# A change to a kernel

A Trainium2 kernel in raw Bass. Each change is traced through the code before it is run; then its result is given, and at the end why.

## The inputs

From the reference program:

~~~python
kernel_name = 'mk_metaformer_d1_conv_nhwc512_r4_04e763'
~~~

The reference program's inputs, by name, type and shape:

~~~text
x: float32 [4, 32, 49, 128]
L0_conv_Wq: float32 [128, 128]
L0_conv_Wk: float32 [128, 128]
L0_conv_Wv: float32 [128, 128]
L0_conv_Wp: float32 [128, 128]
L0_conv_bp: float32 [128]
L0_conv_wq: float32 []
L0_conv_wk: float32 []
L0_conv_wv: float32 []
L0_conv_wa: float32 []
L0_conv_wp: float32 []
L0_ffn_Wg: float32 [128, 8]
L0_ffn_W1: float32 [8, 128, 512]
L0_ffn_b1: float32 [8, 512]
L0_ffn_W2: float32 [8, 512, 128]
L0_ffn_b2: float32 [8, 128]
~~~

## The kernel

This version passes the check below. Parts that the changes do not touch are left out, as marked.

~~~python
from contextlib import ExitStack
import concourse.bass as bass
from concourse import mybir
ALU = mybir.AluOpType
ACT = mybir.ActivationFunctionType
AX = mybir.AxisListType
F32 = mybir.dt.float32
BF16 = mybir.dt.bfloat16
F32R = mybir.dt.float32r
I32 = mybir.dt.int32
F16 = mybir.dt.float16
class Steps:
    def __init__(self, engine, semaphore):
        self.engine, self.semaphore, self.base, self.count = engine, semaphore, 0, 0
# ... lines 15 to 20 left out
def metaformer_block(nc, x, Wq, Wk, Wv, Wp, bp, lif_w, Wg, W1, b1, W2, b2, out):
    T, B, N, C = x.shape
    TB = T * B
    E, _, HID = W1.shape
    HB = HID // 128
    HEADS = 8
    D = C // HEADS
# ... lines 28 to 30 left out
    TOK = TB * N
    TILES = TOK // 128
    R = 7
    G = TILES // R
    SB = 8
    BLOCKS = TB // SB
    BC = SB * N
    LAG = 3
# ... lines 39 to 41 left out
    W = R * 128
    GATE_CUTS = [0, 7, 15, 23, 30, 36, 39, 42, 45, TILES]
    GR = max(b - a for a, b in zip(GATE_CUTS, GATE_CUTS[1:]))
    BT = BLOCKS // T
    CHOOSE_FROM = 11
    SHARE1_AT = 10
# ... lines 48 to 50 left out
    ROWS = 256
    SENDING = 5
    HALVES = ROWS // 128
    CAP = TOK + ROWS
    PIECES = 2 * TOK // ROWS + E - 1
    PIECES += -PIECES % 4
    PAYLOAD = C + 2
    SKIPPED = 2.0 ** 20
    COUNTS = -(-TOK // ROWS)
    assert 2 * TOK % ROWS == 0
# ... lines 61 to 66 stand in the diff
    GATES = len(GATED)
    def tiles(phase, g):
        return GATED[g] if phase else (R * g, R * g + R)
# ... lines 70 to 74 left out
    def sent_until(g):
        return 16 * 2 * sum(GATED[i][1] - GATED[i][0] for i in range(g % SENDING, g, SENDING))
# ... lines 77 to 79 left out
    norm2_slot = {g: norm2_block(g) + LAG + 1 for g in range(GATES)}
    END = max(norm2_slot.values()) + 2
    share1_slot = {}
# ... lines 83 to 88 stand in the diff
        return [g for g in range(GATES) if norm2_slot[g] + behind == slot]
# ... lines 90 to 108 left out
    norm_rank = {x: i for i, x in enumerate(norm_order)}
    item_rank, ring = {}, {}
    for s in range(-1, END):
# ... lines 112 to 117 stand in the diff
            return ctx.enter_context(nc.sbuf_tensor(name, shape, dt))
# ... lines 119 to 125 stand in the diff
        spikes = [sb(f"spikes{i}", [128, 3, SB, NPAD], BF16) for i in range(2)]
        H_all = sb("H_all", [128, 3, 4, SB, N])
        H = [H_all[:, i] for i in range(3)]
# ... lines 129 to 136 left out
        VY = sb("VY", [128, BT, BC])
# ... lines 138 to 141 left out
        identf = sb("identf", [128, 128])
# ... lines 143 to 160 left out
        W2_s = sb("W2_s", [128, E, HB, C])
        b1r = sb("b1r", [E * HB, 128])
        b1c = sb("b1c", [128, E * HB])
        b2b = sb("b2b", [128, E, C])
        rank = sb("rank", [128, E])
        score = sb("score", [128, TILES, 2])
        XG = [sb(f"XG{i}", [128, GR, PAYLOAD]) for i in range(SENDING)]
        w1_high = [sb(f"w1_high{i}", [128, HID], F32R) for i in range(2)]
        w1_low = [sb(f"w1_low{i}", [128, HID], F32R) for i in range(2)]
        rows_high = [sb(f"rows_high{i}", [128, ROWS], F32R) for i in range(2)]
        rows_low = [sb(f"rows_low{i}", [128, ROWS], F32R) for i in range(2)]
        pad_rows = sb("pad_rows", [128, HALVES, PAYLOAD])
# ... lines 173 to 178 left out
        before = sb("before", [128, 128], BF16)
        all_ones = sb("all_ones", [128, 128], BF16)
        filled = sb("filled", [128, E])
        place = [sb(f"place{i}", [128, 2, GR], I32) for i in range(SENDING)]
        upto = sb("upto", [128, E, E])
        region = sb("region", [128, E])
        counts_at = sb("counts_at", [128, COUNTS])
        piece_no = sb("piece_no", [128, PIECES])
        count1 = sb("count1", [128, 5, E])
        piece_rank = sb("piece_rank", [128, PIECES])
        piece_f = sb("piece_f", [128, 2, PIECES])
        piece_expert = sb("piece_expert", [128, PIECES], I32)
        piece_start = sb("piece_start", [128, PIECES], I32)
        region_end = sb("region_end", [128, E], I32)
        rows_in = [sb(f"rows_in{i}", [128, HALVES, PAYLOAD]) for i in range(DEEP)]
# ... lines 194 to 211 stand in the diff
        by_token = nc.dram_tensor("by_token", (2 * TOK, C), F32, kind="Internal").ap()
# ... lines 213 to 215 left out
        ffn_in = sem("ffn_in")
        w1_in = sem("w1_in")
# ... lines 218 to 223 left out
        w_turned = sem("w_turned")
# ... lines 225 to 230 left out
        token_ready = sem("token_ready")
        xn_ready = sem("xn_ready")
        xt_turned = sem("xt_turned")
        ring_done = sem("ring_done")
        ring_copied = sem("ring_copied")
# ... lines 236 to 241 left out
        y_copied = sem("y_copied")
# ... lines 243 to 248 left out
        osp_ready = sem("osp_ready")
        osp_turned = sem("osp_turned")
        res_added = sem("res_added")
# ... lines 252 to 257 stand in the diff
        share1_ready = sem("share1_ready")
# ... lines 259 to 262 left out
        first_ready = sem("first_ready")
        filled_ready = sem("filled_ready")
        ranked = sem("ranked")
        place_ready = sem("place_ready")
        scattered = [sem(f"scattered{i}") for i in range(SENDING)]
        region_ready = sem("region_ready")
        pieces_ready = sem("pieces_ready")
        padded = sem("padded")
        piece_in = [sem(f"piece_in{i}") for i in range(DEEP)]
        piece_read = sem("piece_read")
        piece_turned = sem("piece_turned")
        piece_copied = sem("piece_copied")
        w1_set = sem("w1_set")
        w2_set = sem("w2_set")
        up_done = sem("up_done")
        gelu_done = sem("gelu_done")
        down_done = sem("down_done")
        rows_ready = sem("rows_ready")
        rows_taken = sem("rows_taken")
        rows_sent = [sem(f"rows_sent{i}") for i in range(DEEP)]
# ... lines 283 to 288 left out
        def _(sp):
# ... lines 290 to 302 left out
            sp.wait_ge(rows_padded, 16)
            def reshape_y(i):
                block = y_rows[i * YROWS:i * YROWS + YROWS, :]
                sp.wait_ge(y_copied, i + 1)
                with nc.allow_non_contiguous_dma(reason="a channel's tokens of one image"):
                    sp.dma_start(block[0:BC, :].rearrange("r c -> (r c)").rearrange("(b c n) -> c b n", b=SB, n=N),
                                 y_cols[i % 2][:]).then_inc(y_out[i % 2], 16)
                sp.wait_ge(y_out[i % 2], 16 * (i // 2 + 1))
# ... lines 311 to 338 stand in the diff
            for g in range(G):
                sp.dma_start(shares[g], by_token_v[:, R * g:R * g + R]).then_inc(shares_in[g], 16)
            for g in range(G):
                sp.wait_ge(out_ready, g + 1)
                sp.dma_start(out_v[:, R * g:R * g + R, :], X[:, R * g:R * g + R, :]).then_inc(stored, 16)
            sp.wait_ge(stored, 16 * G)
        @block.gpsimd
        def _(pool):
# ... lines 347 to 376 left out
            pool.memset(chosen[:], 0.0).then_inc(consts, 1)
# ... lines 378 to 398 stand in the diff
                pool.sem_inc(rows_taken, 1)
                for a in range(HALVES):
# ... lines 401 to 406 stand in the diff
            with nc.allow_non_contiguous_dma(reason="a column of biases"):
                for i, w in enumerate((Wq, Wk, Wv, Wp)):
# ... lines 409 to 419 left out
            def normalise(phase, g):
# ... lines 421 to 423 left out
                elif g >= SENDING:
                    act.wait_ge(scattered[g % SENDING], sent_until(g))
                k0, k1 = tiles(phase, g)
                for n in range(k0, k1):
                    dst = XG[g % SENDING][:, n - k0, 0:C] if phase else XN[:, n - k0, :]
                    m = nc.scalar.activation(dst, X[:, n, :], ACT.Identity, scale=ln[:, phase, 5, n:n + 1],
                                             bias=ln[:, phase, 1, n:n + 1])
                m.then_inc(xn_ready, 1)
            def copy_item(item):
# ... lines 433 to 439 stand in the diff
                                         ACT.Copy).then_inc(ring_copied, 1)
                    return
                slot = b + (LAG if w == 3 else 0)
# ... lines 443 to 469 left out
            def copy_y(i):
# ... lines 471 to 473 left out
                nc.scalar.activation(y_cols[i % 2][:].rearrange("p b n -> p (b n)"), PS[:, Y_BANK, 0:BC],
                                     ACT.Copy, scale=D ** -0.5).then_inc(y_copied, 1)
            def gate_exponents():
# ... lines 477 to 483 stand in the diff
                    act.wait_ge(w_turned, 1)
                    nc.scalar.activation(wT[:].rearrange("p a c -> p (a c)"), PS[:, 0, :],
                                         ACT.Copy).then_inc(w_ready, 1)
# ... lines 487 to 489 left out
                for it in ring[slot][0][:1]:
                    copy_item(it)
                if 1 <= slot <= BLOCKS:
# ... lines 493 to 537 stand in the diff
                for r in range(R):
                    n = R * g + r
                    m = nc.scalar.activation(shares[g][:, r, 1, :], shares[g][:, r, 1, :], ACT.Copy,
# ... lines 541 to 543 left out
        def _(v):
# ... lines 545 to 548 left out
            def chain(ins):
                steps.wait(do(ins))
# ... lines 551 to 559 left out
                    norm_mark["sum"] = do(v.tensor_tensor(l[:, 0, :], s[:, 1, :], s[:, 4, :], ALU.add))
# ... lines 561 to 703 left out
                    gate_mark["place"] = do(v.tensor_tensor(
                        t, small[:, 0:n, :], filled[:].unsqueeze(1).to_broadcast([128, n, E]), ALU.add))
# ... lines 706 to 731 left out
            def gate_stage(slot, point):
                for g in gate_group(slot, 1):
                    rank_rows(g, point)
                for g in range(G):
                    if slot == share1_slot[g] and point == SHARE1_AT:
# ... lines 737 to 742 stand in the diff
                for stage in range(6):
# ... lines 744 to 774 left out
            def split_wp():
# ... lines 776 to 778 left out
                chain(v.tensor_tensor(wres[:, 0, :], WpT, wpT[:, 0, :], ALU.subtract))
                chain(v.tensor_copy(wpT[:, 1, :], wres[:, 0, :]))
# ... lines 781 to 786 stand in the diff
            prepare_states()
            v.wait_ge(consts, NCONST)
# ... lines 789 to 794 stand in the diff
                    h, cur = H[slot % 3], slice(lo, hi)
                    last = ("qkv", 3, slot - LAG, 0) if slot >= LAG else ("qkv", 2, slot, 0)
                    v.wait_ge(ring_copied, item_rank[last] + 1)
# ... lines 798 to 830 left out
                    if slot >= LAG:
# ... lines 832 to 835 left out
                        if slot >= BLOCKS:
                            v.wait_ge(osp_ready, ob + 1)
# ... lines 838 to 843 left out
                    split_wp()
# ... lines 845 to 920 stand in the diff
                rows = X[:, R * g:R * g + R, :]
# ... lines 922 to 927 left out
                v.tensor_tensor(rows, rows, shares[g][:, :, 1, :], ALU.add).then_inc(out_ready, 1)
        @block.tensor
        def _(pe):
# ... lines 931 to 934 left out
            m.then_inc(w_turned, 1)
            pe.matmul(PS[:, GATE_BANK, 0:E], ones[:], Wg_s[:], start=True, stop=True).then_inc(wg_summed, 1)
            pe.wait_ge(w_ready, 1)
# ... lines 938 to 945 stand in the diff
                    k0, k1 = (k - first for k in turn_cuts(w, b)[c])
                    pe.wait_ge(xn_ready, norm_rank[w, b] + 1)
                    for r in range(k0, k1):
                        m = pe.transpose(bank[:, (r - k0) * 128:(r - k0) * 128 + 128], XN[:, r, :], identf[:])
                    m.then_inc(ring_done, 1)
                    if item == last_turn(w, b):
                        pe.wait_ge(ring_done, n + 1)
# ... lines 953 to 987 left out
            def query(i):
                pe.wait_ge(kv_masked, i + 1)
                if i:
                    pe.wait_ge(y_copied, i)
# ... lines 992 to 995 left out
            def turn_out(g):
# ... lines 997 to 1002 stand in the diff
# ... lines 1003 to 1006 left out
            def logits1(g):
                pe.wait_ge(wg_split, 1)
# ... lines 1009 to 1014 stand in the diff
# ... lines 1015 to 1017 left out
                m.then_inc(share1_done, 1)
# ... lines 1019 to 1031 left out
            def count_before(g):
# ... lines 1033 to 1035 left out
                for r in range(n):
# ... lines 1037 to 1042 stand in the diff
                for phase, g in norms(slot):
# ... lines 1044 to 1050 left out
                if 1 <= slot <= BLOCKS:
                    key_value(slot - 1)
# ... lines 1053 to 1105 stand in the diff
_INS = ["x", "L0_conv_Wq", "L0_conv_Wk", "L0_conv_Wv", "L0_conv_Wp", "L0_conv_bp", "lif_w", "L0_ffn_Wg",
# ... lines 1107 to 1124 left out
~~~

## The check

Each version is built for the chip and then run in the instruction-level simulator with its race detector on. The run must end, and the outputs must be finite and agree with the reference within bounds. A version can fail by a data race, a semaphore race, a deadlock, NaN or inf, wrong values, a read of memory that it has not written, or a refusal by the build. The simulator fills memory that was never written with NaN and refuses most reads of bytes that still belong to an earlier tile. The race detector takes semaphore waits and drains, with what follows from them, as order. Queue order serves between TensorE's matmuls and transposes, except in the row-tile case below; on another engine it does not order a compute instruction's write after an earlier compute instruction's read, whatever the distance. It also counts as data races, when nothing orders them, two engines on one PSUM bank and 32-partition quadrant, reads included; two matmuls from different row tiles of one tiling mode into one bank and quadrant; and two Pool instructions in which different Q7 cores both read or both write the same 16 partitions, the cores being counted from each operand's start partition. A wait on an engine's compute instruction covers its earlier compute instructions. Most reads of SBUF or PSUM bytes last written under another tensor's name are refused, padding included.

## Change 1, to the kernel above

~~~diff
--- before.py
+++ after.py
@@ -61,6 +61,20 @@
     AHEAD = 2
     DEEP = 4
     assert PIECES % DEEP == 0
+    EARLY_GATES = 4
+    EARLY = -(-(2 * 128 * GATE_CUTS[EARLY_GATES] - E * (ROWS - 1)) // ROWS)
+    B1_SLOT = 4
+    W1_FROM = 11
+    PAD_AT = 15
+    STEP_AT = {(16, 20): 0, (17, 9): 1, (17, 15): 2, (17, 21): 3, (18, 9): 4, (18, 15): 5, (18, 21): 6,
+               (19, 9): 7, (19, 15): 8, (19, 21): 9}
+    ONE_BANK = 12
+    def turn_bank(j):
+        return 7 if j >= ONE_BANK and j % 2 else 0
+    def down_bank(j):
+        return 6 if j >= ONE_BANK and j % 2 else 1
+    def steps_in(slot):
+        return [k for (at, point), k in STEP_AT.items() if at == slot]
     x_v = x.rearrange("t b n c -> (t b n) c").rearrange("(k p) c -> p k c", p=128)
     out_v = out.rearrange("t b n c -> (t b n) c").rearrange("(k p) c -> p k c", p=128)
     GATED = list(zip(GATE_CUTS[:-1], GATE_CUTS[1:]))
@@ -83,6 +97,7 @@
     for g in range(G):
         share1_slot[g] = min(s for s in range(END) if s > norm1_slot[g] and s not in share1_slot.values()
                              and s not in norm2_slot.values())
+    assert B1_SLOT not in share1_slot.values() and B1_SLOT not in norm2_slot.values()
     assert all(share1_slot[(GATED[g][1] - 1) // R] < norm2_slot[g] for g in range(GATES))
     assert all(norm2_slot[g] < norm2_slot[g + 1] for g in range(GATES - 1))
     def gate_group(slot, behind):
@@ -112,6 +127,11 @@
         ring[s] = ring_items(s)
         for it in ring[s][0] + ring[s][1]:
             item_rank[it] = len(item_rank)
+    RING, KVT_BANK, KV_BANK, Y_BANK, GATE_BANK, OUT_BANK, UP_BANK = 0, 2, 3, 5, 6, 7, 2
+    slot_items = {s: sum(len(ring[i][0] + ring[i][1]) for i in range(-1, s)) for s in range(-1, END)}
+    TAIL_ITEMS = [item_rank[it] for s in range(BLOCKS, END) for it in ring[s][0] + ring[s][1]]
+    def ring_bank(n):
+        return OUT_BANK if n in TAIL_ITEMS else RING + n % 2
     ctx = ExitStack()
     with ctx:
         def sb(name, shape, dt=F32):
@@ -119,7 +139,6 @@
         def sem(name):
             return ctx.enter_context(nc.semaphore(name))
         PS = ctx.enter_context(nc.psum_tensor("PS", [128, 8, 512], F32))
-        RING, KVT_BANK, KV_BANK, Y_BANK, GATE_BANK, OUT_BANK = 0, 2, 3, 5, 6, 7
         X = sb("X", [128, TILES, C])
         XN = sb("XN", [128, R, C])
         xT = sb("xT", [128, TOK])
@@ -194,18 +213,20 @@
         target = [sb(f"target{i}", [128, HALVES], I32) for i in range(DEEP)]
         lneps1 = sb("lneps1", [128, 1])
         lneps2 = sb("lneps2", [128, 1])
-        gelu_first = sb("gelu_first", [128, 1])
+        done256 = sb("done256", [128, E + 1])
+        early_upto = sb("early_upto", [128, E])
         hid = [sb(f"hid{i}", [128, HB, ROWS]) for i in range(2)]
         w2_now = [sb(f"w2_now{i}", [128, HB * C])[:] for i in range(2)]
         rows_out = [osp[:].bitcast(F32)[:, i * ROWS:(i + 1) * ROWS].rearrange("p (a c) -> p a c", a=HALVES)
                     for i in range(DEEP)]
-        spare = VY[:].rearrange("p n b -> p (n b)")
+        spare = xT[:, E * HID:TOK]
         passed = spare[:, 0:2 * PIECES * E].rearrange("p (k j e) -> p k j e", k=2, e=E)
         tally = spare[:, 2 * PIECES * E:2 * PIECES * E + E * COUNTS].rearrange("p (e m) -> p e m", e=E)
-        W1_s = H_all[:].rearrange("p i w s n -> p (i w s n)")[:, 0:E * HID].rearrange("p (e h) -> p e h", e=E)
+        W1_s = xT[:, 0:E * HID].rearrange("p (e h) -> p e h", e=E)
+        spare_h = H_all[:].rearrange("p i w s n -> p (i w s n)")
         y_rows = nc.dram_tensor("y_rows", (BLOCKS * YROWS, C), F16, kind="Internal").ap()
         shares = ([xT[:, i * 2 * W:(i + 1) * 2 * W] for i in range(3)]
-                  + [W1_s.rearrange("p e h -> p (e h)")[:, i * 2 * W:(i + 1) * 2 * W] for i in range(2)]
+                  + [spare_h[:, i * 2 * W:(i + 1) * 2 * W] for i in range(2)]
                   + [W2_s[:].rearrange("p e b c -> p (e b c)")[:, i * 2 * W:(i + 1) * 2 * W] for i in range(2)])
         shares = [a.rearrange("p (n k c) -> p n k c", k=2, c=C) for a in shares]
         by_expert = nc.dram_tensor("by_expert", (E * CAP + ROWS, PAYLOAD), F32, kind="Internal").ap()
@@ -252,6 +273,8 @@
         logits_done = sem("logits_done")
         gate_in = sem("gate_in")
         gate_scaled = sem("gate_scaled")
+        b1_turned = sem("b1_turned")
+        b1_copied = sem("b1_copied")
         wg_summed = sem("wg_summed")
         wg_split = sem("wg_split")
         share1_done = sem("share1_done")
@@ -311,28 +334,46 @@
                 if i >= 2:
                     sp.wait_ge(hy_used, i - 1)
                 sp.dma_start_transpose(y_turned[i % 2][:], block).then_inc(y_back[i % 2], 16)
-            for i in range(BLOCKS):
+            def load_w1(part):
+                last = (E * HID - 1) // BC
+                sp.wait_ge(ring_done, item_rank["qkv", 2, last, 0] + 1)
+                sp.wait_ge(share1_done, (E * HID - 1) // W + 1)
+                sp.dma_start(W1_s[:, 2 * part:2 * part + 2], W1[2 * part:2 * part + 2].rearrange("e c h -> c e h")
+                             ).then_inc(w1_in, 16)
+            def fetch(j):
+                start = sp.value_load(piece_start[0:1, j:j + 1], min_val=0, max_val=E * CAP)
+                sp.wait_ge(piece_read, j + 1)
+                sp.dma_start(rows_in[j % DEEP][:], by_expert[bass.ds(start, ROWS), :]
+                             .rearrange("(p a) c -> p a c", a=HALVES)).then_inc(piece_in[j % DEEP], 16)
+            def scattered_until(groups):
+                for i in range(SENDING):
+                    last = max((g for g in range(groups) if g % SENDING == i), default=None)
+                    if last is not None:
+                        sp.wait_ge(scattered[i], sent_until(last + SENDING))
+            for i in range(BLOCKS - 1):
                 reshape_y(i)
-            sp.wait_ge(osp_ready, BLOCKS)
-            sp.dma_start(W1_s, W1.rearrange("e c h -> c e h")).then_inc(w1_in, 16)
+                if 0 <= i - W1_FROM < 4:
+                    load_w1(i - W1_FROM)
+            sp.wait_ge(pieces_ready, 1)
+            scattered_until(EARLY_GATES)
+            for j in range(DEEP):
+                fetch(j)
+            reshape_y(BLOCKS - 1)
+            for j in range(DEEP, PAD_AT):
+                fetch(j)
             sp.wait_ge(region_ready, 1)
             pad_src = pad_rows[:]
             for e in range(E // 2):
                 end = sp.value_load(region_end[0:1, e:e + 1], min_val=e * CAP, max_val=e * CAP + TOK)
                 sp.dma_start(by_expert[bass.ds(end, ROWS), :].rearrange("(p a) c -> p a c", a=HALVES),
                              pad_src).then_inc(padded, 16)
-            sp.wait_ge(pieces_ready, 1)
-            first_starts = [sp.value_load(piece_start[0:1, j:j + 1], min_val=0, max_val=E * CAP) for j in range(DEEP)]
+            for j in range(PAD_AT, EARLY):
+                fetch(j)
+            sp.wait_ge(pieces_ready, 2)
             sp.wait_ge(padded, 16 * (E + 1))
-            for i in range(SENDING):
-                last = max(g for g in range(GATES) if g % SENDING == i)
-                sp.wait_ge(scattered[i], sent_until(last + SENDING))
-            for j in range(PIECES):
-                start = (first_starts[j] if j < DEEP else
-                         sp.value_load(piece_start[0:1, j:j + 1], min_val=0, max_val=E * CAP))
-                sp.wait_ge(piece_read, j + 1)
-                sp.dma_start(rows_in[j % DEEP][:], by_expert[bass.ds(start, ROWS), :]
-                             .rearrange("(p a) c -> p a c", a=HALVES)).then_inc(piece_in[j % DEEP], 16)
+            scattered_until(GATES)
+            for j in range(EARLY, PIECES):
+                fetch(j)
             for b in range(DEEP):
                 sp.wait_ge(rows_sent[b], 16 * HALVES * (PIECES // DEEP))
             sp.wait_ge(down_done, PIECES + AHEAD)
@@ -378,21 +419,9 @@
             m = steps.mark(pool.memset(pad_rows[:], 0.0))
             steps.wait(m)
             pool.memset(pad_rows[:, :, C:C + 1], SKIPPED).then_inc(consts, 1)
-            def scatter(g):
-                pool.wait_ge(place_ready, 2 * g + 2)
-                pool.wait_ge(first_ready, g + 1)
-                pool.wait_ge(token_ready, g + 1)
-                pool.wait_ge(xn_ready, norm_rank[1, g] + 1)
-                for r in range(GATED[g][1] - GATED[g][0]):
-                    for k in range(2):
-                        pool.indirect_dma_start(by_expert, bass.IndirectOffsetOnAxis(
-                            ap=place[g % SENDING][:, k, r:r + 1], axis=0), XG[g % SENDING][:, r, :], None).then_inc(scattered[g % SENDING], 16)
-            for slot in range(-1, END):
-                for g in gate_group(slot, 1):
-                    scatter(g)
             last_row = pool.alloc_register("last_row")
             pool.reg_mov(last_row, 2 * TOK - 1)
-            for j in range(PIECES):
+            def send(j):
                 b = j % DEEP
                 pool.wait_ge(piece_read, DEEP + j + 1)
                 pool.wait_ge(rows_ready, AHEAD + j + 1)
@@ -401,6 +430,25 @@
                     pool.indirect_dma_start(by_token, bass.IndirectOffsetOnAxis(
                         ap=target[b][:, a:a + 1], axis=0), rows_out[b][:, a, :], None,
                         bounds_check=last_row, oob_is_err=False).then_inc(rows_sent[b], 16)
+            def scatter(g, sent_at={}):
+                pool.wait_ge(place_ready, 2 * g + 2)
+                pool.wait_ge(first_ready, g + 1)
+                pool.wait_ge(token_ready, g + 1)
+                pool.wait_ge(xn_ready, norm_rank[1, g] + 1)
+                for r in range(GATED[g][1] - GATED[g][0]):
+                    for j, at in sent_at.items():
+                        if at == r:
+                            send(j)
+                    for k in range(2):
+                        pool.indirect_dma_start(by_expert, bass.IndirectOffsetOnAxis(
+                            ap=place[g % SENDING][:, k, r:r + 1], axis=0), XG[g % SENDING][:, r, :], None).then_inc(scattered[g % SENDING], 16)
+            for slot in range(-1, END):
+                for g in gate_group(slot, 1):
+                    steps_now = [k - 1 for k in steps_in(slot - 1)[-1:] + steps_in(slot)[:-1] if k]
+                    n = GATED[g][1] - GATED[g][0]
+                    scatter(g, {j: 1 + i * (n - 1) // len(steps_now) for i, j in enumerate(steps_now)})
+            for j in range(max(STEP_AT.values()), PIECES):
+                send(j)
         NCONST = 13
         @block.scalar
         def _(act):
@@ -433,7 +481,7 @@
                 kind, w, b, c = item
                 n = item_rank[item]
                 act.wait_ge(ring_done, n + 1)
-                bank = PS[:, RING + n % 2, :]
+                bank = PS[:, ring_bank(n), :]
                 if kind == "turn":
                     k0, k1 = turn_cuts(w, b)[c]
                     nc.scalar.activation(xT[:, 128 * k0:128 * k1], bank[:, 0:128 * (k1 - k0)],
@@ -477,7 +525,30 @@
                 act.wait_ge(gate_scaled, 2)
                 nc.scalar.activation(below[:], below[:], ACT.Exp).then_inc(gate_exp, 1)
                 nc.scalar.activation(below2[:, 1], below2[:, 0], ACT.Exp).then_inc(gate_exp, 1)
-                nc.scalar.activation(gelu_first[:], lneps1[:], ACT.Gelu)
+            def expert_on_act(j):
+                return act.value_load(piece_expert[0:1, j:j + 1], min_val=0, max_val=E - 1)
+            def gelu(j):
+                b = j % 2
+                e = expert_on_act(j)
+                act.wait_ge(down_done, j + 1)
+                for hb in range(HB):
+                    act.wait_ge(up_done, HB * (j + AHEAD) + hb + 1)
+                    nc.scalar.activation(hid[b][:, hb, :], PS[:, UP_BANK + hb, 0:ROWS], ACT.Gelu,
+                                         bias=b1c[:, bass.ds(e * HB + hb, 1)]).then_inc(gelu_done, 1)
+            def set_w2(j):
+                b = j % 2
+                if j in (0, EARLY):
+                    act.wait_ge(pieces_ready, 2 if j else 1)
+                e = expert_on_act(j)
+                act.wait_ge(down_done, j + 1)
+                nc.scalar.activation(w2_now[b],
+                                     W2_s[:].rearrange("p e b c -> p (e b c)")[:, bass.ds(e * HB * C, HB * C)],
+                                     ACT.Copy).then_inc(w2_set, 1)
+            def piece_on_act(j):
+                if j == 0:
+                    act.wait_ge(b1_copied, 1)
+                set_w2(j)
+                gelu(j)
             for slot in range(-1, END):
                 if slot < 0:
                     spread(0, 0)
@@ -493,45 +564,34 @@
                     mask_kv(slot - 1)
                 for it in ring[slot][0][1:]:
                     copy_item(it)
+                late_steps = steps_in(slot) if slot > BLOCKS else []
+                for k in late_steps[:1]:
+                    piece_on_act(k)
                 if slot >= 0:
                     for x_ in norms(slot):
                         spread(*x_)
                 if 1 <= slot <= BLOCKS:
                     copy_y(slot - 1)
+                for k in late_steps[1:2]:
+                    piece_on_act(k)
                 if slot >= 0:
                     for x_ in norms(slot):
                         normalise(*x_)
                 for it in ring[slot][1]:
                     copy_item(it)
-            act.wait_ge(region_ready, 1)
-            for e in range(E // 2, E):
-                end = act.value_load(region_end[0:1, e:e + 1], min_val=e * CAP, max_val=e * CAP + TOK)
-                act.dma_start(by_expert[bass.ds(end, ROWS), :].rearrange("(p a) c -> p a c", a=HALVES),
-                              pad_rows[:]).then_inc(padded, 16)
-            act.dma_start(by_expert[E * CAP:E * CAP + ROWS, :].rearrange("(p a) c -> p a c", a=HALVES),
-                          pad_rows[:]).then_inc(padded, 16)
+                for k in late_steps[2:] if slot > BLOCKS else steps_in(slot):
+                    piece_on_act(k)
+            for j in range(max(STEP_AT.values()) + 1, PIECES):
+                piece_on_act(j)
+                if j == PAD_AT - DEEP:
+                    act.wait_ge(region_ready, 1)
+                    for e in range(E // 2, E):
+                        end = act.value_load(region_end[0:1, e:e + 1], min_val=e * CAP, max_val=e * CAP + TOK)
+                        act.dma_start(by_expert[bass.ds(end, ROWS), :].rearrange("(p a) c -> p a c", a=HALVES),
+                                      pad_rows[:]).then_inc(padded, 16)
+                    act.dma_start(by_expert[E * CAP:E * CAP + ROWS, :].rearrange("(p a) c -> p a c", a=HALVES),
+                                  pad_rows[:]).then_inc(padded, 16)
             gate_exponents()
-            def expert_on_act(j):
-                return act.value_load(piece_expert[0:1, j:j + 1], min_val=0, max_val=E - 1)
-            def gelu(j, b):
-                e = expert_on_act(j)
-                act.wait_ge(down_done, j + 1)
-                for hb in range(HB):
-                    act.wait_ge(up_done, HB * (j + AHEAD) + hb + 1)
-                    nc.scalar.activation(hid[b][:, hb, :], PS[:, hb, 0:ROWS], ACT.Gelu,
-                                         bias=b1c[:, bass.ds(e * HB + hb, 1)]).then_inc(gelu_done, 1)
-            def set_w2(j, b):
-                e = expert_on_act(j)
-                act.wait_ge(down_done, j + 1)
-                nc.scalar.activation(w2_now[b],
-                                     W2_s[:].rearrange("p e b c -> p (e b c)")[:, bass.ds(e * HB * C, HB * C)],
-                                     ACT.Copy).then_inc(w2_set, 1)
-            act.wait_ge(pieces_ready, 1)
-            set_w2(0, 0)
-            for j in range(PIECES):
-                gelu(j, j % 2)
-                if j < PIECES - 1:
-                    set_w2(j + 1, (j + 1) % 2)
             act.wait_ge(shares_ready, 1)
             for g in range(G):
                 act.wait_ge(shares_in[g], 16)
@@ -737,6 +797,11 @@
                         first_share(g)
                 for g in gate_group(slot, 0):
                     choose(g, point - CHOOSE_FROM)
+                if (slot, point) in STEP_AT:
+                    piece_step(STEP_AT[slot, point])
+                if slot == B1_SLOT and point == SHARE1_AT:
+                    v.wait_ge(b1_turned, 1)
+                    v.tensor_copy(b1c[:], PS[:, GATE_BANK, 0:E * HB]).then_inc(b1_copied, 1)
             def first_norm():
                 v.wait_ge(x_in[0], 16)
                 row_stats(range(R))
@@ -781,6 +846,101 @@
                 chain(v.tensor_tensor(wres[:, 1, :], wres[:, 0, :], wpT[:, 1, :], ALU.subtract))
                 v.tensor_copy(wpT[:, 2, :], wres[:, 1, :]).then_inc(wp_split, 1)
                 v.wait_ge(wp_split, 1)
+            def set_up(j, b):
+                e = v.value_load(piece_expert[0:1, j:j + 1], min_val=0, max_val=E - 1)
+                w1 = W1_s.rearrange("p e h -> p (e h)")[:, bass.ds(e * HID, HID)]
+                v.wait_ge(up_done, HB * (j + 1))
+                v.tensor_copy(w1_high[b % 2][:], w1).then_inc(w1_set, 1)
+                if j >= AHEAD:
+                    rows_up(j, b)
+                v.wait_ge(w1_set, 2 * j + 1)
+                v.tensor_tensor(w1_low[b % 2][:], w1, w1_high[b % 2][:].bitcast(F32), ALU.subtract).then_inc(w1_set, 1)
+                if j >= AHEAD:
+                    rows_down(j, b)
+            def rows_up(j, b):
+                v.wait_ge(piece_turned, j + 1)
+                v.tensor_copy(rows_high[b % 2][:], PS[:, turn_bank(j), 0:ROWS]).then_inc(piece_copied, 1)
+            def rows_down(j, b):
+                v.wait_ge(piece_copied, 2 * j + 1)
+                v.tensor_tensor(rows_low[b % 2][:], PS[:, turn_bank(j), 0:ROWS], rows_high[b % 2][:].bitcast(F32),
+                                ALU.subtract).then_inc(piece_copied, 1)
+            def set_target(j, b, n):
+                v.wait_ge(piece_turned, j + 1)
+                if not (isinstance(n, int) and n == 0):
+                    v.wait_ge(rows_sent[b], 16 * HALVES * n)
+                v.scalar_tensor_tensor(target[b][:], rows_in[b][:, :, C + 1], piece_rank[:, j:j + 1],
+                                       rows_in[b][:, :, C], ALU.not_equal, ALU.add).then_inc(piece_read, 1)
+            def add_b2(j, b):
+                e = v.value_load(piece_expert[0:1, j:j + 1], min_val=0, max_val=E - 1)
+                v.wait_ge(down_done, AHEAD + j + 1)
+                b2_e = b2b[:].rearrange("p e c -> p (e c)")[:, bass.ds(e * C, C)]
+                v.tensor_tensor(rows_out[b], PS[:, down_bank(j), 0:ROWS].rearrange("p (a c) -> p a c", a=HALVES),
+                                b2_e.unsqueeze(1).to_broadcast([128, HALVES, C]), ALU.add).then_inc(rows_ready, 1)
+            def next_piece(j):
+                set_up(j + AHEAD, (j + AHEAD) % DEEP)
+                add_b2(j, j % DEEP)
+                set_target(j + AHEAD, (j + AHEAD) % DEEP, (j + AHEAD) // DEEP)
+            def piece_step(k):
+                if k == 0:
+                    v.wait_ge(w1_in, 16 * 4)
+                    for j in range(AHEAD):
+                        set_up(j, j)
+                    for j in range(AHEAD):
+                        rows_up(j, j)
+                        rows_down(j, j)
+                        set_target(j, j, 0)
+                else:
+                    next_piece(k - 1)
+            spread_to = lambda a, n: a.unsqueeze(1).to_broadcast([128, n, E])
+            def count_pieces(less):
+                chain(v.scalar_tensor_tensor(count1[:, 0], filled[:], -float(less), region[:], ALU.add, ALU.subtract))
+                chain(v.tensor_tensor(tally, counts_at[:].unsqueeze(1).to_broadcast([128, E, COUNTS]),
+                                      count1[:, 0].unsqueeze(2).to_broadcast([128, E, COUNTS]), ALU.is_lt))
+                chain(v.tensor_reduce(count1[:, 1], tally, AX.X, ALU.add))
+            def add_up(pieces_of, sums):
+                chain(v.tensor_tensor(tally[:, :, 0:E], upto[:], spread_to(pieces_of, E), ALU.mult))
+                chain(v.tensor_reduce(sums, tally[:, :, 0:E], AX.X, ALU.add))
+            def find_experts(j0, j1, sums):
+                n, cols = j1 - j0, slice(j0, j1)
+                chain(v.tensor_tensor(passed[:, 0, 0:n], piece_no[:, 0:n].unsqueeze(2).to_broadcast([128, n, E]),
+                                      spread_to(sums, n), ALU.is_ge))
+                chain(v.tensor_reduce(piece_f[:, 0, cols], passed[:, 0, 0:n], AX.X, ALU.add))
+                chain(v.tensor_scalar(piece_f[:, 0, cols], piece_f[:, 0, cols], E - 1.0, None, ALU.min))
+                do(v.tensor_scalar(piece_rank[:, cols], piece_f[:, 0, cols], -1.0, float(E), ALU.mult, ALU.add))
+                chain(v.tensor_copy(piece_expert[:, cols], piece_f[:, 0, cols]))
+            def find_starts(j0, j1, skips):
+                n, cols = j1 - j0, slice(j0, j1)
+                chain(v.tensor_tensor(passed[:, 1, 0:n], passed[:, 0, 0:n], spread_to(skips, n), ALU.mult))
+                chain(v.tensor_reduce(piece_f[:, 1, cols], passed[:, 1, 0:n], AX.X, ALU.add))
+                chain(v.scalar_tensor_tensor(piece_f[:, 1, cols], piece_no[:, 0:n], float(ROWS), piece_f[:, 1, cols],
+                                             ALU.mult, ALU.add))
+            def early_pieces():
+                count_pieces(ROWS - 1)
+                add_up(count1[:, 1], early_upto[:])
+                find_experts(0, EARLY, early_upto[:])
+                chain(v.tensor_scalar(count1[:, 3], count1[:, 1], -float(ROWS), float(CAP), ALU.mult, ALU.add))
+                find_starts(0, EARLY, count1[:, 3])
+                v.tensor_copy(piece_start[:, 0:EARLY], piece_f[:, 1, 0:EARLY]).then_inc(pieces_ready, 1)
+                v.wait_ge(pieces_ready, 1)
+            def early_rows():
+                chain(v.tensor_scalar(early_upto[:], early_upto[:], float(EARLY), float(ROWS), ALU.min, ALU.mult))
+                do(v.memset(done256[:, E:E + 1], 0.0))
+                do(v.tensor_copy(done256[:, 0:1], early_upto[:, 0:1]))
+                chain(v.tensor_tensor(done256[:, 1:E], early_upto[:, 1:E], early_upto[:, 0:E - 1], ALU.subtract))
+            def later_pieces():
+                do(v.tensor_scalar(count1[:, 2], count1[:, 1], float(ROWS), None, ALU.mult))
+                chain(v.scalar_tensor_tensor(count1[:, 4], done256[:, 0:E], -1.0 / ROWS, count1[:, 1], ALU.mult, ALU.add))
+                add_up(count1[:, 4], count1[:, 0])
+                find_experts(EARLY, PIECES, count1[:, 0])
+            def later_starts():
+                cols = slice(EARLY, PIECES)
+                chain(v.scalar_tensor_tensor(count1[:, 3], done256[:, 1:E + 1], float(CAP), count1[:, 2], ALU.add,
+                                             ALU.subtract))
+                find_starts(EARLY, PIECES, count1[:, 3])
+                chain(v.tensor_scalar(piece_f[:, 1, cols], piece_f[:, 1, cols], done256[:, 0:1], None, ALU.add))
+                v.tensor_scalar(piece_start[:, cols], piece_f[:, 1, cols], float(E * CAP), None,
+                                ALU.min).then_inc(pieces_ready, 1)
+                v.wait_ge(pieces_ready, 2)
             v.sem_inc(piece_read, DEEP)
             v.sem_inc(rows_ready, AHEAD)
             first_norm()
@@ -789,6 +949,8 @@
             chain(v.tensor_copy(filled[:], region[:]))
             split_wg()
             for slot in range(END):
+                if slot == BLOCKS:
+                    early_pieces()
                 if slot < SLOTS:
                     lo = 0 if slot < BLOCKS else 3
                     hi = 4 if slot >= LAG else 3
@@ -845,76 +1007,20 @@
             v.wait_ge(filled_ready, GATES)
             chain(v.tensor_copy(region_end[:], filled[:]))
             v.sem_inc(region_ready, 1)
-            spread_to = lambda a, n: a.unsqueeze(1).to_broadcast([128, n, E])
-            chain(v.tensor_tensor(count1[:, 0], filled[:], region[:], ALU.subtract))
-            chain(v.tensor_tensor(tally, counts_at[:].unsqueeze(1).to_broadcast([128, E, COUNTS]),
-                                  count1[:, 0].unsqueeze(2).to_broadcast([128, E, COUNTS]), ALU.is_lt))
-            chain(v.tensor_reduce(count1[:, 1], tally, AX.X, ALU.add))
-            chain(v.tensor_tensor(tally[:, :, 0:E], upto[:], spread_to(count1[:, 1], E), ALU.mult))
-            chain(v.tensor_reduce(count1[:, 2], tally[:, :, 0:E], AX.X, ALU.add))
-            chain(v.tensor_scalar(count1[:, 3], count1[:, 1], -float(ROWS), float(CAP), ALU.mult, ALU.add))
-            chain(v.tensor_tensor(passed[:, 0], piece_no[:].unsqueeze(2).to_broadcast([128, PIECES, E]),
-                                  spread_to(count1[:, 2], PIECES), ALU.is_ge))
-            chain(v.tensor_reduce(piece_f[:, 0], passed[:, 0], AX.X, ALU.add))
-            chain(v.tensor_scalar(piece_f[:, 0], piece_f[:, 0], E - 1.0, None, ALU.min))
-            chain(v.tensor_scalar(piece_rank[:], piece_f[:, 0], -1.0, float(E), ALU.mult, ALU.add))
-            chain(v.tensor_copy(piece_expert[:], piece_f[:, 0]))
-            chain(v.tensor_tensor(passed[:, 1], passed[:, 0], spread_to(count1[:, 3], PIECES), ALU.mult))
-            chain(v.tensor_reduce(piece_f[:, 1], passed[:, 1], AX.X, ALU.add))
-            chain(v.scalar_tensor_tensor(piece_f[:, 1], piece_no[:], float(ROWS), piece_f[:, 1], ALU.mult, ALU.add))
-            chain(v.tensor_scalar(piece_start[:], piece_f[:, 1], float(E * CAP), None, ALU.min))
-            v.wait_ge(ffn_in, 16 * 3)
-            v.wait_ge(w_turned, 2)
-            v.wait_ge(w1_in, 16)
-            v.tensor_copy(b1c[:], PS[:, 1, 0:E * HB]).then_inc(pieces_ready, 1)
-            v.wait_ge(pieces_ready, 1)
+            step = max(STEP_AT.values())
+            piece_step(step + 1)
+            count_pieces(0)
+            early_rows()
+            piece_step(step + 2)
+            later_pieces()
+            piece_step(step + 3)
+            later_starts()
             v.tensor_tensor(below[:], below[:], bc(ln[:, 1, 5, :]), ALU.mult).then_inc(gate_scaled, 1)
             v.tensor_tensor(below2[:, 0], below2[:, 0], ln[:, 1, 5, :], ALU.mult).then_inc(gate_scaled, 1)
-            def set_up(j, b):
-                e = v.value_load(piece_expert[0:1, j:j + 1], min_val=0, max_val=E - 1)
-                w1 = W1_s.rearrange("p e h -> p (e h)")[:, bass.ds(e * HID, HID)]
-                v.wait_ge(up_done, HB * (j + 1))
-                v.tensor_copy(w1_high[b % 2][:], w1).then_inc(w1_set, 1)
-                if j >= AHEAD:
-                    rows_up(j, b)
-                v.wait_ge(w1_set, 2 * j + 1)
-                v.tensor_tensor(w1_low[b % 2][:], w1, w1_high[b % 2][:].bitcast(F32), ALU.subtract).then_inc(w1_set, 1)
-                if j >= AHEAD:
-                    rows_down(j, b)
-            def rows_up(j, b):
-                v.wait_ge(piece_turned, j + 1)
-                v.tensor_copy(rows_high[b % 2][:], PS[:, 6 + b % 2, 0:ROWS]).then_inc(piece_copied, 1)
-            def rows_down(j, b):
-                v.wait_ge(piece_copied, 2 * j + 1)
-                v.tensor_tensor(rows_low[b % 2][:], PS[:, 6 + b % 2, 0:ROWS], rows_high[b % 2][:].bitcast(F32),
-                                ALU.subtract).then_inc(piece_copied, 1)
-            def set_target(j, b, n):
-                v.wait_ge(piece_turned, j + 1)
-                if not (isinstance(n, int) and n == 0):
-                    v.wait_ge(rows_sent[b], 16 * HALVES * n)
-                v.scalar_tensor_tensor(target[b][:], rows_in[b][:, :, C + 1], piece_rank[:, j:j + 1],
-                                       rows_in[b][:, :, C], ALU.not_equal, ALU.add).then_inc(piece_read, 1)
-            def add_b2(j, b):
-                e = v.value_load(piece_expert[0:1, j:j + 1], min_val=0, max_val=E - 1)
-                v.wait_ge(down_done, AHEAD + j + 1)
-                b2_e = b2b[:].rearrange("p e c -> p (e c)")[:, bass.ds(e * C, C)]
-                v.tensor_tensor(rows_out[b], PS[:, 4 + b % 2, 0:ROWS].rearrange("p (a c) -> p a c", a=HALVES),
-                                b2_e.unsqueeze(1).to_broadcast([128, HALVES, C]), ALU.add).then_inc(rows_ready, 1)
-            def next_piece(j, b, n):
-                b2, n2 = (b + AHEAD) % DEEP, n + (b + AHEAD) // DEEP
-                set_up(j + AHEAD, b2)
-                add_b2(j, b)
-                set_target(j + AHEAD, b2, n2)
-            for j in range(AHEAD):
-                set_up(j, j)
-            for j in range(AHEAD):
-                rows_up(j, j)
-                rows_down(j, j)
-                set_target(j, j, 0)
-            for j in range(PIECES - AHEAD):
-                next_piece(j, j % DEEP, j // DEEP)
-            for b in range(DEEP - AHEAD, DEEP):
-                add_b2(PIECES - DEEP + b, b)
+            for k in range(step + 4, PIECES - AHEAD + 1):
+                piece_step(k)
+            for j in range(PIECES - AHEAD, PIECES):
+                add_b2(j, j % DEEP)
             gate_shares()
             for g in range(G):
                 v.wait_ge(shares_in[g], 16)
@@ -938,8 +1044,11 @@
             def ring_item(item):
                 kind, w, b, c = item
                 n = item_rank[item]
-                bank = PS[:, RING + n % 2, :]
-                if n >= 2:
+                bank = PS[:, ring_bank(n), :]
+                if n in TAIL_ITEMS:
+                    pe.wait_ge(ring_copied, n)
+                    pe.wait_ge(res_added, sum(norm2_slot[i] <= b + LAG - 1 for i in range(GATES)))
+                elif n >= 2:
                     pe.wait_ge(ring_copied, n - 1)
                 if kind == "turn":
                     first = tiles(w, b)[0]
@@ -997,6 +1106,9 @@
                 pe.wait_ge(osp_ready, norm2_block(g) + 1)
                 if g:
                     pe.wait_ge(res_added, g)
+                tail = [n for n in TAIL_ITEMS if n < slot_items[norm2_slot[g]]]
+                if tail:
+                    pe.wait_ge(ring_copied, max(tail) + 1)
                 k0, k1 = GATED[g]
                 for k in range(k0, k1):
                     m = pe.transpose(PS[:, OUT_BANK, :].bitcast(BF16)[:, (k - k0) * 128:(k - k0) * 128 + 128],
@@ -1009,6 +1121,8 @@
                 pe.wait_ge(ring_copied, item_rank[last_turn(0, g)] + 1)
                 if g:
                     pe.wait_ge(share1_ready, g)
+                if share1_slot[g] > B1_SLOT:
+                    pe.wait_ge(b1_copied, 1)
                 ranked_groups = sum(norm2_slot[i] < share1_slot[g] for i in range(GATES))
                 if ranked_groups:
                     pe.wait_ge(filled_ready, ranked_groups)
@@ -1037,6 +1151,53 @@
                     m = pe.matmul(small[:, r + 1:n + 1, :], all_ones[:],
                                   chosen[:, r:r + 1, :].to_broadcast([128, n - r, E]), start=False, stop=(r == n - 1))
                 m.then_inc(ranked, 1)
+            def turn_piece(j, b, n):
+                pe.wait_ge(piece_in[b], 16 * (n + 1))
+                if j:
+                    pe.wait_ge(piece_copied, 2 * (j - 1 if j <= ONE_BANK else j - 2) + 2)
+                else:
+                    pe.wait_ge(ring_copied, min(TAIL_ITEMS))
+                if j == ONE_BANK + 1:
+                    pe.wait_ge(res_added, GATES)
+                    pe.wait_ge(ring_copied, len(item_rank))
+                for a in range(HALVES):
+                    m = pe.transpose(PS[:, turn_bank(j), a * 128:a * 128 + 128], rows_in[b][:, a, 0:C], identf[:])
+                m.then_inc(piece_turned, 1)
+            def up(j, b):
+                pe.wait_ge(piece_copied, 2 * j + 2)
+                if j:
+                    pe.wait_ge(gelu_done, HB * j)
+                else:
+                    pe.wait_ge(y_copied, BLOCKS)
+                for hb in range(HB):
+                    cols = slice(hb * 128, hb * 128 + 128)
+                    high, low = w1_high[b % 2][:, cols], w1_low[b % 2][:, cols]
+                    rows, rows_l = rows_high[b % 2][:], rows_low[b % 2][:]
+                    pe.matmul(PS[:, UP_BANK + hb, 0:ROWS], high, rows, start=True, stop=False)
+                    pe.matmul(PS[:, UP_BANK + hb, 0:ROWS], high, rows_l, start=False, stop=False)
+                    pe.matmul(PS[:, UP_BANK + hb, 0:ROWS], low, rows, start=False, stop=True).then_inc(up_done, 1)
+            def down(j, b, last=False):
+                if last:
+                    pe.wait_ge(gelu_done, HB * (j + 1))
+                pe.wait_ge(rows_ready, j + 2 if j <= ONE_BANK else j + 1)
+                if j == ONE_BANK + 1:
+                    pe.wait_ge(filled_ready, GATES)
+                for a in range(HALVES):
+                    for hb in range(HB):
+                        m = pe.matmul(PS[:, down_bank(j), a * 128:a * 128 + 128], hid[b % 2][:, hb, a * 128:a * 128 + 128],
+                                      w2_now[b % 2][:, hb * C:hb * C + C], start=(hb == 0), stop=(hb == HB - 1))
+                m.then_inc(down_done, 1)
+            def next_products(j):
+                turn_piece(j + AHEAD, (j + AHEAD) % DEEP, (j + AHEAD) // DEEP)
+                up(j + 1, (j + 1) % DEEP)
+                down(j, j % DEEP)
+            def piece_products(k):
+                if k == 0:
+                    turn_piece(0, 0, 0)
+                    turn_piece(1, 1, 0)
+                    up(0, 0)
+                else:
+                    next_products(k - 1)
             pe.sem_inc(up_done, AHEAD * HB)
             pe.sem_inc(down_done, AHEAD)
             for slot in range(-1, END):
@@ -1053,53 +1214,27 @@
                 for g in range(G):
                     if slot == share1_slot[g]:
                         logits1(g)
+                if slot == B1_SLOT:
+                    pe.wait_ge(ffn_in, 16 * 3)
+                    pe.wait_ge(share1_ready, sum(at < B1_SLOT for at in share1_slot.values()))
+                    pe.transpose(PS[:, GATE_BANK, 0:E * HB], b1r[:], identf[0:E * HB, 0:E * HB]).then_inc(b1_turned, 1)
                 for g in gate_group(slot, 0):
                     logits(g)
                 for it in ring[slot][0][first:]:
                     ring_item(it)
                 if 1 <= slot <= BLOCKS:
                     query(slot - 1)
+                late_steps = steps_in(slot)
+                for k in late_steps[:-1]:
+                    piece_products(k)
                 for it in ring[slot][1]:
                     ring_item(it)
+                for k in late_steps[-1:]:
+                    piece_products(k)
                 for g in gate_group(slot, 0):
                     count_before(g)
-            pe.wait_ge(ffn_in, 16 * 3)
-            pe.wait_ge(ring_copied, len(item_rank))
-            pe.transpose(PS[:, 1, 0:E * HB], b1r[:], identf[0:E * HB, 0:E * HB]).then_inc(w_turned, 1)
-            def turn_piece(j, b, n):
-                pe.wait_ge(piece_in[b], 16 * (n + 1))
-                for a in range(HALVES):
-                    m = pe.transpose(PS[:, 6 + b % 2, a * 128:a * 128 + 128], rows_in[b][:, a, 0:C], identf[:])
-                m.then_inc(piece_turned, 1)
-            def up(j, b):
-                pe.wait_ge(piece_copied, 2 * j + 2)
-                if j:
-                    pe.wait_ge(gelu_done, HB * j)
-                for hb in range(HB):
-                    cols = slice(hb * 128, hb * 128 + 128)
-                    high, low = w1_high[b % 2][:, cols], w1_low[b % 2][:, cols]
-                    rows, rows_l = rows_high[b % 2][:], rows_low[b % 2][:]
-                    pe.matmul(PS[:, hb, 0:ROWS], high, rows, start=True, stop=False)
-                    pe.matmul(PS[:, hb, 0:ROWS], high, rows_l, start=False, stop=False)
-                    pe.matmul(PS[:, hb, 0:ROWS], low, rows, start=False, stop=True).then_inc(up_done, 1)
-            def down(j, b, last=False):
-                if last:
-                    pe.wait_ge(gelu_done, HB * (j + 1))
-                pe.wait_ge(rows_ready, j + 1)
-                for a in range(HALVES):
-                    for hb in range(HB):
-                        m = pe.matmul(PS[:, 4 + b % 2, a * 128:a * 128 + 128], hid[b % 2][:, hb, a * 128:a * 128 + 128],
-                                      w2_now[b % 2][:, hb * C:hb * C + C], start=(hb == 0), stop=(hb == HB - 1))
-                m.then_inc(down_done, 1)
-            turn_piece(0, 0, 0)
-            turn_piece(1, 1, 0)
-            up(0, 0)
-            def next_products(j, b, n):
-                turn_piece(j + AHEAD, (b + AHEAD) % DEEP, n + (b + AHEAD) // DEEP)
-                up(j + 1, (b + 1) % DEEP)
-                down(j, b)
-            for j in range(PIECES - AHEAD):
-                next_products(j, j % DEEP, j // DEEP)
+            for k in range(max(STEP_AT.values()) + 1, PIECES - AHEAD + 1):
+                piece_products(k)
             up(PIECES - 1, DEEP - 1)
             down(PIECES - 2, DEEP - 2)
             down(PIECES - 1, DEEP - 1, last=True)
~~~

### Trace

1. The hunks, in order.
   - Constants: EARLY, STEP_AT, turn_bank, down_bank and B1_SLOT, plus an assert on slot 4.
   - Banks: the last ring items move to OUT_BANK 7, up goes to banks 2..5, turns to 0/7, down to 1/6.
   - SBUF: gelu_first goes; done256 and early_upto are new. spare moves from VY to xT[:,E*HID:], W1_s from H_all to xT[:,0:E*HID], and two shares stay in H_all.
   - Semaphores: b1_turned and b1_copied are new; pieces_ready now reaches 2 and w1_in 64.
   - SP: W1 in four parts, early fetches, pads between fetches.
   - Pool: sends placed inside scatters.
   - Act: pieces run inside slots, pads after piece 11.
   - Vector: early and later piece tables, piece_step inside slots.
   - PE: b1 transposed at slot 4, pieces inside slots.

2. Sizes. The cuts and R=7 fit TILES=49, so TOK=6272. With N=49, BLOCKS=16 and BC=392. Four W1 parts of two give E=8; four up banks give HID=512. PIECES=49+7=56 and COUNTS=25. W1_s takes 4096 of xT's 6272 columns and leaves 2176. passed needs 896 and tally 200, so they fit. The H_all shares need 3584 of 4704. EARLY=ceil((7680-2040)/256)=23.

3. Does W1 overwrite xT too soon? `load_w1` waits on ring_done for block 4095//392=10 and on share1_done 5, whose groups reach column 4480. The Vector code treats `("qkv", 2, ...)` as its slot's last such item. The PE reads of columns under 4096 are then complete, and act's copies precede them. Vector waits `w1_in, 16 * 4`, the full sum of four DMAs; the Trainium skill's DMA page accepts only the full count as landed. Closed.

4. Does early_pieces write xT[4096:] during reads? It runs at slot 16. Vector has by then waited for the ring copies behind block 15. The first-share reads are assigned to free slots after each norm1 slot. Those norm1 slots are not printed; nothing printed places the last share at 16 or later.

5. Does the early table name only finished rows? `filled - 255 - region > 256m` counts floor(count/256). norm2_slot is 6, 8, 11, 13, 15, 16, 17, 18, 19, and ranking follows one slot later, so gates 0..3 are counted at slot 16. The eight floors lose at most 2040 of 7680, leaving at least 23 pieces. SP waits `scattered_until(EARLY_GATES)`. Each of scattered[0..3] is asked for its first group's sum; group 5 reuses slot 0 only after act has waited for that sum. Later scatters write other rows.

6. Later starts. For local piece j and expert f the formula gives 256j + f*CAP - 256*sum(n_e, e<f) + sum(done_e, e<=f). That is f*CAP + done_f + 256 times the index inside the expert. done256[E]=0 serves the past-the-end case, clamped to E*CAP. Columns 23..55 are disjoint from those read earlier, and both SP and act wait for pieces_ready 2. The values are right.

7. b1 at slot 4. PE waits ffn_in 48 and the earlier share1_ready; Vector copies bank 6 and raises b1_copied. Later logits1 waits for it. `piece_on_act(0)` also waits for it, which carries the W2_s wait that was removed. b2b is covered through b1_turned on Vector.

8. Bank 7. A tail item for block b waits res_added for gates with norm2_slot <= b+2, while turn_out waits for tail copies of earlier slots. Could turn_out be overwritten in its own slot? ring starts at slot -1, so it prepares the following slot, and block b's projection is issued in slot b+2. The count then includes that slot's own gate. Tail items also wait in a chain, `ring_copied, n`. Bank 7 alternates in order.

9. Piece banks. turn(0) waits for every non-tail copy, which frees banks 0 and 1. up(0) waits y_copied 16, after the kv masks. turn(12) waits piece 11. turn(13), bank 7, waits piece 11, res_added 9 and all ring copies. turn(14) waits piece 12. down(j<=12) waits rows_ready j+2, meaning add_b2(j-1). down(13), bank 6, waits filled_ready 9. down(14) waits add_b2(12). No bank has two users at once.

10. Operand buffers. Act now does set_w2(j) and then gelu(j). up(j+1) waits gelu_done 4(j+1), which covers set_w2(j) before down(j). down_done j+1 means down(j-2) ended, which frees w2_now and hid. Fetch(j) waits set_target(j-4), itself behind piece_turned. add_b2(j) follows set_target(j), which waited for send(j-4).

11. Cycle among pieces. Vector step k: set_up(k+1), rows(k+1), add_b2(k-1), target(k+1). PE step k: turn(k+1), up(k), down(k-1). turn needs Vector step k-1; up(k) needs act piece k-1; down(k-1) needs add_b2(k-2), also Vector step k-1. Step 0: turn(1) needs piece_copied 2, which rows_down(0) gives. No cycle.

12. Pool order. Slot 17 sends 0,1 at rows 1,2. Slot 18 sends 2,3,4 at rows 1,1,2. Slot 19 sends 5,6,7. Slot 20 sends 8, then 9 onward: none missed. Step 5 at (18,15) needs send(2), which stands behind place_ready 14. CHOOSE_FROM=11 suggests ranking lies below point 10, but the body of rank_rows is left out. Step 8 at (19,15) likewise needs send(5) behind place_ready 16.

13. SP order. Fetches 0..3 need slot 16's table and the scatters of gates 0..3. reshape_y(15) precedes fetch 4, which is needed at (17,21). Fetch 14 needs set_target(10), Vector step 9 at (19,21), before region_ready. Act's pads follow piece 11, ahead of SP's need at fetch 23. Vector raises region_ready before step 10. No cycle in the printed lines. Whether points 20 and 21 are reached in slots 16..19 stands in left-out lines.

14. Same-engine hazards in the tables: the `do` calls for piece_rank, done256 and count1[:,2] are each followed by a chain whose wait covers them. The last pieces_ready is waited on before Vector loads the new experts.

15. Forecast: a pass. The riskiest access is an early fetch of by_expert beside later scatters, closed by the floor count and scattered_until(4). The remaining risk is a hang between Vector's timed steps and Pool's scatter-before-send order, resting on unprinted ranking points.

Verdict before the run: it passes the check (chance of passing: 73 in 100).

### Result

The version passed the check. It also gave the right result on a Trainium2 chip.

## Why change 1 passed

A near version failed with a semaphore race:

~~~text
SemaphoreRace: DVE (I-8298) waits for semaphore $185 rows_sent0 >= 96, which can be met by Pool (I-1472) (incremented it to 80), Pool (I-1473) (incremented it to 96) and also by Pool (I-1495) (incremented it to 112), Pool (I-1496) (incremented it to 128): on hardware the wait may pass after either.
~~~

From that version to this one:

~~~diff
--- before.py
+++ after.py
@@ -448,5 +448,5 @@
                     n = GATED[g][1] - GATED[g][0]
                     scatter(g, {j: 1 + i * (n - 1) // len(steps_now) for i, j in enumerate(steps_now)})
-            for j in range(max(STEP_AT.values()) - 1, PIECES):
+            for j in range(max(STEP_AT.values()), PIECES):
                 send(j)
         NCONST = 13
~~~

The place that the near version broke was the split of `send` between Pool's scatters and its final loop. `STEP_AT` puts step 0 in slot 16, steps 1, 2, 3 in slot 17, steps 4, 5, 6 in slot 18 and steps 7, 8, 9 in slot 19. `steps_now` therefore gives sends 0, 1 in slot 17, then 2, 3, 4, then 5, 6, 7, and 8 in slot 20. `range(max(STEP_AT.values()), PIECES)` continues at 9, so every piece is sent once.

The near version starts at 8 and sends piece 8 twice. Each send raises its `rows_sent[b]` by 32. Pieces 0, 4 and 8 bring `rows_sent0` to 96. I-1472 and I-1473 are the two halves of send 8 (80, 96), and I-1495 and I-1496 are its repeat (112, 128). The DVE wait for 96 fits `set_target(12, 0, 3)`. Nothing orders the repeat's increments after that wait or after the first pair's increments, so either pair can meet it. In this version the next send on that semaphore is 12. It needs `piece_read` 17, which `set_target(12)` itself raises after the wait.

The deciding rule, that no unordered increment may also meet a wait, comes from the check and the message; the counts come from the code.

The trace in hindsight. The forecast was right. Step 12 decided it: sends 0,1, then 2,3,4, then 5,6,7, then 8, "then 9 onward: none missed". The recount agrees. The step stated no separate test for a repeated send, though its list shows none; step 10 ties target reuse to send(j-4). Steps 4, 8, 12 and 13 rested on left-out lines: norm1 slots, the slot of each tail item, the ranking points, and whether points 20 and 21 are reached. The gate slots in step 5 also use the left-out `norm2_block`. The pass settles the feared hang between Vector's timed steps and Pool's scatters in the simulator, and the chip run gave the right result.

To carry over. When part of a loop of DMA sends is moved into earlier slots, list every index sent by both parts and check that each occurs exactly once. A repeated send adds increments that can also meet an existing wait on its semaphore.
